# A change to a kernel

A Trainium2 kernel in Tile for eight cores. Each change is traced through the code before it is run; then its result is given, and at the end why.

## The inputs

From the reference program:

~~~python
kernel_name = 'mk_flamingo_gated_d1_seqx_r4_e060ec'
~~~

The reference program's inputs, by name, type and shape, before any split over the cores:

~~~text
x: bfloat16 [32, 128, 512]
ctx_512: bfloat16 [32, 128, 128]
g_xattn: bfloat16 [1]
g_ffn: bfloat16 [1]
L0_ffn_Wg1: bfloat16 [8, 512]
L0_ffn_Wg2: bfloat16 [8, 8]
L0_ffn_Wup: bfloat16 [8, 256, 512]
L0_ffn_bup: bfloat16 [8, 256]
L0_ffn_Wdown: bfloat16 [8, 512, 256]
L0_ffn_bdown: bfloat16 [8, 512]
~~~

## The kernel

This version passes the check below.

~~~python
import concourse.tile as tile
from concourse import bass, mybir
from concourse.libnrt import PhysicalAddress, get_dma_mask_from_physical
from concourse.masks import make_identity
from concourse.replica_groups import logical_to_physical_core_id
BF = mybir.dt.bfloat16
F32 = mybir.dt.float32
AF = mybir.ActivationFunctionType
ALU = mybir.AluOpType
AX = mybir.AxisListType
CORES = ("core_a", "core_b", "hbm")
GROUPS = [list(range(8))]
LO, HI = 1.0e-18, 1.0e18
def input_shard_spec():
    return {
        "x": (CORES, None, None),
        "ctx_512": (CORES, None, None),
        "L0_ffn_Wup": (CORES, None, None),
        "L0_ffn_Wdown": (CORES, None, None),
    }
def kernel(tc, ins, outs):
    nc = tc.nc
    x, ctx = ins["x"], ins["ctx_512"]
    out = outs[0]
    NB = 4
    with (
        tc.sbuf_pool(name="const", bufs=1) as cp,
        tc.sbuf_pool(name="work", bufs=2) as wp,
        tc.psum_pool(name="ps", bufs=1) as pp,
        tc.tile_pool(name="dram", bufs=1, space=bass.MemoryType.DRAM) as dp,
    ):
        def ps(shape, dt, tag, bufs):
            return pp.tile(shape, dt, name=tag, tag=tag, bufs=bufs)
        xt_all = cp.tile([128, NB, 512], BF, name="xt")
        xt = [xt_all[:, b, :] for b in range(NB)]
        ct = cp.tile([128, NB, 128], BF, name="ct")
        wu = cp.tile([128, 2, 512], BF, name="wu")
        wd = cp.tile([128, 4, 256], BF, name="wd")
        nc.sync.dma_start(out=xt[0], in_=x[0])
        nc.scalar.dma_start(out=ct[:], in_=ctx.rearrange("b s d -> s b d"))
        nc.sync.dma_start(out=xt[1], in_=x[1])
        nc.scalar.dma_start(out=wu[:], in_=ins["L0_ffn_Wup"][0].rearrange("(c p) d -> p c d", p=128))
        nc.sync.dma_start(out=wd[:], in_=ins["L0_ffn_Wdown"][0].rearrange("(c p) h -> p c h", p=128))
        nc.sync.dma_start(out=xt[2], in_=x[2])
        nc.sync.dma_start(out=xt[3], in_=x[3])
        bup_r = cp.tile([16, 128], BF, name="bup_r")
        wg1_r = cp.tile([8, 512], BF, name="wg1_r")
        w2 = cp.tile([128, 8, 8], BF, name="w2")
        bdn = cp.tile([8, 512], BF, name="bdn")
        bdx = cp.tile([128, 8, 512], BF, name="bdx")
        xb = [cp.tile([128, 512], F32, name=f"xb{b}") for b in range(2)]
        scs = [cp.tile([128, 2, 8], BF, name=f"scs{h}") for h in range(2)]
        sct = [cp.tile([128, 2, 8], F32, name=f"sct{h}") for h in range(2)]
        gx = cp.tile([128, 2], BF, name="gx")
        nc.sync.dma_start(out=gx[:, 0:1], in_=ins["g_xattn"][:].partition_broadcast(128))
        nc.sync.dma_start(out=gx[:, 1:2], in_=ins["g_ffn"][:].partition_broadcast(128))
        nc.sync.dma_start(out=bup_r[:], in_=ins["L0_ffn_bup"].rearrange("e (c p) -> (e c) p", p=128))
        nc.sync.dma_start(out=wg1_r[:], in_=ins["L0_ffn_Wg1"][:, :])
        nc.sync.dma_start(out=w2[:], in_=ins["L0_ffn_Wg2"][:, :].partition_broadcast(128))
        nc.sync.dma_start(out=bdn[:], in_=ins["L0_ffn_bdown"][:, :])
        me = nc.sync.partition_id()
        mh = cp.tile([128, 1], F32, name="mh")
        nc.gpsimd.memset(mh[:], -0.5)
        zero = cp.tile([128, 1], F32, name="zero")
        nc.gpsimd.memset(zero[:], 0.0)
        ident = cp.tile([128, 128], BF, name="ident")
        make_identity(nc, ident[:])
        ones = cp.tile([128, 1], F32, name="ones")
        mask = cp.tile([128, 8], F32, name="mask")
        vx = cp.tile([128, NB, 8, 17], BF, name="vx")
        tg = cp.tile([128, 2], F32, name="tg")
        sel = cp.tile([8, 8, 128], BF, name="sel")
        k8 = cp.tile([128, NB, 8], F32, name="k8")
        kTs = cp.tile([128, NB * 128], BF, name="kTs")
        kp = cp.tile([128, 8, NB, 128], BF, name="kp")
        rc = cp.tile([128, NB, 2, 16], F32, name="rc")
        x2_all = cp.tile([128, NB, 512], BF, name="x2")
        x2 = [x2_all[:, b, :] for b in range(NB)]
        qT_all = cp.tile([128, NB, 512], BF, name="qT")
        qT = [qT_all[:, b, :] for b in range(NB)]
        xT_all = cp.tile([128, 4, NB * 128], BF, name="xT")
        xT = [xT_all[:, :, h * 256:(h + 1) * 256] for h in range(2)]
        scT = [cp.tile([8, 256], BF, name=f"scT{h}") for h in range(2)]
        scD = [dp.tile([8, 256], BF, name=f"scD{h}") for h in range(2)]
        bc = [cp.tile([128, 8, 256], BF, name=f"bc{h}") for h in range(2)]
        h1a = cp.tile([128, 8, 2, 256], BF, name="h1a")
        h2 = [cp.tile([128, 16, 256], BF, name=f"h2{h}") for h in range(2)]
        eu = cp.tile([128, 8, 1024], BF, name="eu")
        ed = cp.tile([128, 8, 1024], BF, name="ed")
        mu = cp.tile([128, 1024], BF, name="mu")
        md = cp.tile([128, 1024], BF, name="md")
        zt = md[:, 0:512]
        PIECES = [(0, 0, 512), (1, 0, 512), (2, 0, 256), (2, 256, 512), (3, 0, 256), (3, 256, 512)]
        ev = [cp.tile([128, 8, hi - lo], BF, name=f"ev{i}") for i, (_, lo, hi) in enumerate(PIECES)]
        ym = [cp.tile([128, hi - lo], BF, name=f"ym{i}") for i, (_, lo, hi) in enumerate(PIECES)]
        bup = cp.tile([128, 16], F32, name="bup")
        wg1 = cp.tile([128, 32], BF, name="wg1")
        wuT = eu[:].rearrange("p e (c h) -> p e c h", c=4)
        wdT = ed[:].rearrange("p e (c o) -> p e c o", c=2)
        outv = out.rearrange("(r b) s d -> b s r d", b=NB)
        def stats_part(st, k, src):
            nc.vector.bn_stats(st[:, k, :], src)
        class Moments:
            def __init__(self, st):
                self.st = st
                self.mv = wp.tile([128, 2], F32, name="mv", bufs=4)
                self.rs = wp.tile([128, 1], F32, name="rs", bufs=4)
                self.ve = wp.tile([128, 1], F32, name="ve", bufs=4)
                self.steps = [self.aggregate, self.shift]
            def aggregate(self):
                nc.vector.bn_aggr(self.mv[:], self.st[:])
            def shift(self):
                nc.vector.tensor_scalar(self.ve[:], self.mv[:, 1:2], 1e-5, None, ALU.add)
                nc.gpsimd.tensor_tensor(self.rs[:], self.ve[:], mh[:], ALU.pow)
            def __iter__(self):
                return iter((self.mv, self.rs))
        def stats_end(st):
            m = Moments(st)
            m.aggregate()
            m.shift()
            return m
        def stats_start(src):
            st = wp.tile([128, 1, 6], F32, name="st", bufs=4)
            stats_part(st, 0, src)
            return Moments(st)
        def stats(src):
            st = wp.tile([128, 1, 6], F32, name="st", bufs=4)
            stats_part(st, 0, src)
            return stats_end(st)
        def center(b, ms):
            mv, rs = ms
            xn = wp.tile([128, 512], BF, name="xn", bufs=4)
            src = xt[b].rearrange("p (k g d) -> p k g d", g=4, d=16)
            dst = xn[:].rearrange("p (g k d) -> p k g d", g=4, d=16)
            if b < 2:
                nc.vector.tensor_scalar(dst, src, mv[:, 0:1], rs[:], ALU.subtract, ALU.mult)
            else:
                nm = wp.tile([128, 1], F32, name="nm")
                nc.gpsimd.tensor_scalar(nm[:], mv[:, 0:1], -1.0, None, ALU.mult)
                nc.gpsimd.tensor_scalar(dst, src, nm[:], rs[:], ALU.add, ALU.mult)
            return xn
        def turn(xn):
            pq = ps([128, 512], BF, "m", 2)
            for g in range(4):
                nc.tensor.transpose(pq[:, g * 128:(g + 1) * 128], xn[:, g * 128:(g + 1) * 128], ident[:])
            return pq
        def score(b, kv, pT):
            sp = ps([128, 512], F32, "s", 3)
            nc.tensor.matmul(sp[:], lhsT=kp[:, kv, b, :], rhs=qT[b], start=True, stop=True)
            nc.scalar.activation(pT[b][:, kv, :], sp[:], AF.Exp, scale=0.25)
        def pv(b, hf, pT):
            po = ps([128, 16, 17], F32, "o", 1)
            for kk in range(4):
                for g in range(4):
                    nc.tensor.matmul(po[:, kk * 4 + g, :], lhsT=pT[:, hf * 4 + kk, g * 128:(g + 1) * 128], rhs=vx[:, b, hf * 4 + kk, :], start=True, stop=True)
            return po
        st2 = [cp.tile([128, 2, 6], F32, name=f"st2{b}") for b in range(NB)]
        def mix(b, hf, po, t, eng=None):
            r = rc[:, b, hf, :]
            c = slice(hf * 256, (hf + 1) * 256)
            def scale():
                nc.vector.scalar_tensor_tensor(
                    t[:, c].rearrange("p (h d) -> p h d", d=16),
                    po[:, :, 0:16], tg[:, 0:1], r.unsqueeze(2).to_broadcast([128, 16, 16]), ALU.mult, ALU.mult)
            return [
                lambda: nc.vector.reciprocal(r, po[:, :, 16]),
                scale,
                lambda: (eng or nc.vector).tensor_tensor(x2[b][:, c], t[:, c], xt[b][:, c], ALU.add),
                lambda: stats_part(st2[b], hf, x2[b][:, c]),
            ]
        def weave(*lists):
            for i in range(max(map(len, lists))):
                for one in lists:
                    if i < len(one):
                        one[i]()
        def norm2(b, ms):
            mv, rs = ms
            xm = wp.tile([128, 512], BF, name="xm")
            nc.vector.tensor_scalar(xm[:], x2[b], mv[:, 0:1], rs[:], ALU.subtract, ALU.mult)
            return xm
        def put_xT(b, pq):
            o = (b % 2) * 128
            nc.vector.tensor_copy(xT[b // 2][:, :, o:o + 128], pq[:].rearrange("p (c t) -> p c t", c=4))
        def gate_z(h):
            pz = ps([128, 2, 8], F32, "m", 2)
            for j in range(2):
                for dc in range(4):
                    nc.tensor.matmul(pz[:, j, :], lhsT=xT[h][:, dc, j * 128:(j + 1) * 128], rhs=wg1[:, dc * 8:dc * 8 + 8], start=dc == 0, stop=dc == 3)
            th = wp.tile([128, 2, 8], F32, name="th")
            nc.scalar.activation(th[:], pz[:], AF.Tanh)
            return th
        def gate_logits(th):
            pr = wp.tile([128, 2, 8, 8], F32, name="pr")
            for j in range(2):
                nc.vector.tensor_tensor(pr[:, j, :, :], th[:, j, :].unsqueeze(1).to_broadcast([128, 8, 8]), w2[:], ALU.mult)
            lg = wp.tile([128, 2, 8], F32, name="lg")
            nc.vector.tensor_reduce(lg[:], pr[:], AX.X, ALU.add)
            return lg
        def gate_steps(h, lg, sc):
            t8 = wp.tile([128, 2, 8], F32, name="t8")
            lr = wp.tile([128, 2, 8], F32, name="lr")
            mm = wp.tile([128, 2], F32, name="mm")
            kk = k8[:, 2 * h:2 * h + 2, :]
            def best():
                for j in range(2):
                    nc.vector.max(t8[:, j, :], lg[:, j, :])
            def pair():
                nc.vector.tensor_copy(kk[:, :, 0:2], t8[:, :, 0:2])
                nc.vector.tensor_tensor(mm[:], t8[:, :, 0], t8[:, :, 1], ALU.add)
            def strike():
                for j in range(2):
                    nc.vector.match_replace(lr[:, j, :], kk[:, j, :], lg[:, j, :], -3.0e38)
            def squash():
                nc.vector.scalar_tensor_tensor(lg[:], mm[:].unsqueeze(2).to_broadcast([128, 2, 8]), -0.5, lg[:], ALU.mult, ALU.add)
                nc.scalar.activation(t8[:], lg[:], AF.Tanh)
                nc.vector.tensor_scalar(lr[:], lr[:], -1.0e38, 0.5, ALU.is_lt, ALU.mult)
            return [
                best, pair, strike, squash,
                lambda: nc.vector.scalar_tensor_tensor(sc[:], t8[:], 1.0, lr[:], ALU.add, ALU.mult),
            ]
        def gate_top(h, lg):
            sc = scs[h]
            for step in gate_steps(h, lg, sc):
                step()
            return sc
        def turn_scores(sc):
            pc = ps([8, 256], BF, "m", 2)
            for j in range(2):
                nc.tensor.transpose(pc[:, j * 128:(j + 1) * 128], sc[:, j, :], ident[:])
            return pc
        def put_scT(h, pc):
            nc.vector.tensor_copy(scT[h][:], pc[:])
        def gate_t(h, sc):
            put_scT(h, turn_scores(sc))
        def gate_spread(h, eng=nc.sync):
            eng.dma_start(out=scD[h][:], in_=scT[h][:])
            for lo in (0, 4):
                eng.dma_start(out=bc[h][:, lo:lo + 4, :], in_=scD[h][lo:lo + 4, :].partition_broadcast(128))
        def gate_bc(h):
            for e2 in range(4):
                pb = ps([128, 2, 256], F32, "m", 2)
                for j in range(2):
                    nc.tensor.matmul(pb[:, j, :], lhsT=sel[:, 2 * e2 + j, :], rhs=scT[h][:], start=True, stop=True)
                nc.vector.tensor_copy(bc[h][:, 2 * e2:2 * e2 + 2, :], pb[:])
        def up(h, e, tag):
            pu = ps([128, 2, 256], F32, tag, 3 if tag == "s" else 2)
            up_mm(pu, h, e)
            return pu
        def up_mm(pu, h, e, hcs=range(2), t=slice(0, 256)):
            for hc in hcs:
                for dc in range(4):
                    nc.tensor.matmul(pu[:, hc, t], lhsT=wuT[:, e, dc, hc * 128:(hc + 1) * 128], rhs=xT[h][:, dc, t], start=dc == 0, stop=dc == 3)
        def gated(h, e, h1):
            nc.vector.tensor_tensor(h2[h][:, 2 * e:2 * e + 2, :], h1[:], bc[h][:, e, :].unsqueeze(1).to_broadcast([128, 2, 256]), ALU.mult)
        def silu(h, e, pu):
            h1 = wp.tile([128, 2, 256], BF, name="h1", bufs=4) if h else h1a[:, e, :, :]
            for hc in range(2):
                k = 2 * e + hc
                nc.scalar.activation(h1[:, hc, :], pu[:, hc, :], AF.Silu, bias=bup[:, k:k + 1])
            if h:
                gated(h, e, h1)
        def down(i, tag, hooks={}):
            b, lo, hi = PIECES[i]
            o = (b % 2) * 128
            pd = ps([128, hi - lo], F32, tag, 3 if tag == "s" else 1)
            if b == 0:
                nc.tensor.matmul(pd[:], lhsT=scT[b // 2][:, o:o + 128], rhs=bdn[:, lo:hi], start=True, stop=False)
            for eh in range(16):
                nc.tensor.matmul(pd[:], lhsT=h2[b // 2][:, eh, o:o + 128], rhs=wdT[:, eh // 2, eh % 2, lo:hi], start=b > 0 and eh == 0, stop=eh == 15)
                if eh in hooks:
                    hooks[eh]()
            return pd
        def weigh(h):
            nc.vector.tensor_scalar(sct[h][:], scs[h][:], tg[:, 1:2], None, ALU.mult)
        def bias(b, *es):
            for e in es:
                nc.vector.scalar_tensor_tensor(xb[b % 2][:], bdx[:, e, :], sct[b // 2][:, b % 2, e:e + 1], xb[b % 2][:] if e else x2[b], ALU.mult, ALU.add)
        def emit(i, pd, cc):
            b, lo, hi = PIECES[i]
            nc.vector.scalar_tensor_tensor(ym[i][:], pd[:], tg[:, 1:2], (xb[b % 2] if b else x2[b])[:, lo:hi], ALU.mult, ALU.add)
            sem = cc.sems[2 + i]
            for arm in tc.SwitchCoreId([mybir.EngineType.Pool], n=128):
                rank = arm.logical % 8
                cores = [logical_to_physical_core_id(arm.logical - rank + r, arm.node_id_4) for r in range(8)]
                to = PhysicalAddress.from_phys(cores[0], node_id=arm.node_id_4)
                masks = [get_dma_mask_from_physical(c, cores[0]) for c in cores]
                if rank == 0:
                    cc.wait_inc(sem, sum(m.bit_count() for m in masks[1:]), acquire=[ev[i][:]])
                else:
                    cc.remote_dma(ev[i][:, rank, :], ym[i][:], remote_sem=sem, pid=to.pnc, routing_id=to.rid, dma_engine_mask=masks[rank])
            with tc.If(me == 0):
                nc.sync.dma_start(out=outv[b, :, 0, lo:hi], in_=ym[i][:])
                nc.sync.dma_start(out=outv[b, :, 1:8, lo:hi], in_=ev[i][:, 1:8, :])
        def shifted(b):
            def at(tile):
                return tile[:, bass.ds(b, 1), :].rearrange("p o f -> p (o f)")
            def key(kv):
                return kp[:, kv, bass.ds(b, 1), :].rearrange("p o t -> p (o t)")
            q = wp.tile([128, 512], BF, name="qs", bufs=1)
            nc.vector.tensor_copy(q[:], at(qT_all))
            nm = wp.tile([128, 4, 8], BF, name="nmx", bufs=1)
            mx = wp.tile([128, 4], F32, name="mx", bufs=2)
            for g in range(4):
                for hf in range(2):
                    sp = ps([128, 4, 128], F32, "m", 2)
                    nc.tensor.matmul(sp[:], lhsT=q[:, g * 128:(g + 1) * 128], rhs=kp[:, hf * 4:hf * 4 + 4, bass.ds(b, 1), :].rearrange("p k o t -> p (k o) t"), start=True, stop=True)
                    nc.vector.tensor_reduce(mx[:], sp[:], AX.X, ALU.max)
                    nc.vector.tensor_scalar(nm[:, g, hf * 4:hf * 4 + 4], mx[:], -1.0, None, ALU.mult)
            pm = ps([8, 512], BF, "m", 2)
            for g in range(4):
                nc.tensor.transpose(pm[:, g * 128:(g + 1) * 128], nm[:, g, :], ident[:])
            mT = wp.tile([8, 512], BF, name="mT", bufs=1)
            nc.vector.tensor_copy(mT[:], pm[:])
            pT = wp.tile([128, 8, 512], BF, name="pT", bufs=4)
            t = wp.tile([128, 512], BF, name="t", bufs=4)
            kc = wp.tile([128, 128], BF, name="kc", bufs=2)
            for kv in range(8):
                nc.vector.tensor_copy(kc[:], key(kv))
                sp = ps([128, 512], F32, "m", 2)
                nc.tensor.matmul(sp[:], lhsT=kc[:], rhs=q[:], start=True, stop=False)
                nc.tensor.matmul(sp[:], lhsT=sel[:, kv, :], rhs=mT[:], start=False, stop=True)
                nc.scalar.activation(pT[:, kv, :], sp[:], AF.Exp, scale=0.25)
            v = wp.tile([128, 8, 17], BF, name="vs", bufs=1)
            nc.vector.tensor_copy(v[:], vx[:, bass.ds(b, 1), :, :].rearrange("p o k d -> p (o k) d"))
            r = wp.tile([128, 16], F32, name="rs1", bufs=2)
            for hf in range(2):
                po = ps([128, 16, 17], F32, "o", 1)
                for kk in range(4):
                    for g in range(4):
                        nc.tensor.matmul(po[:, kk * 4 + g, :], lhsT=pT[:, hf * 4 + kk, g * 128:(g + 1) * 128], rhs=v[:, hf * 4 + kk, :], start=True, stop=True)
                nc.vector.reciprocal(r[:], po[:, :, 16])
                nc.vector.scalar_tensor_tensor(
                    t[:, hf * 256:(hf + 1) * 256].rearrange("p (h d) -> p h d", d=16),
                    po[:, :, 0:16], tg[:, 0:1], r[:].unsqueeze(2).to_broadcast([128, 16, 16]), ALU.mult, ALU.mult)
            nc.vector.tensor_tensor(t[:], t[:], at(xt_all), ALU.add)
            nc.vector.tensor_copy(at(x2_all), t[:])
            mv, rs = stats(t[:])
            xm = wp.tile([128, 512], BF, name="xm")
            nc.vector.tensor_scalar(xm[:], t[:], mv[:, 0:1], rs[:], ALU.subtract, ALU.mult)
            pq = turn(xm)
            nc.vector.tensor_copy(xT_all[:, :, bass.ds(b * 128, 128)], pq[:].rearrange("p (c t) -> p c t", c=4))
        ENG = {mybir.EngineType.Activation, mybir.EngineType.PE, mybir.EngineType.DVE, mybir.EngineType.Pool}
        with (
            tc.collective(
                replica_groups=GROUPS, shared_outs=[eu[:], ed[:]] + [e[:] for e in ev], sems=2 + len(PIECES)
            ) as cc,
            tc.manual_schedule(engines=ENG),
        ):
            pT = [wp.tile([128, 8, 512], BF, name="pT", bufs=4) for b in range(NB)]
            t = [wp.tile([128, 512], BF, name="t", bufs=4) for b in range(NB)]
            def scores(b, *kvs):
                for kv in kvs:
                    score(b, kv, pT)
            def attend(b, hf, eng=None):
                return mix(b, hf, pv(b, hf, pT[b]), t[b], eng)
            def keys(kv, eng):
                o = kp[:, kv, :, :].rearrange("p b t -> p (b t)")
                if eng is nc.gpsimd:
                    eng.tensor_scalar(o, kTs[:], zero[:], mask[:, kv:kv + 1], ALU.add, ALU.mult)
                elif eng is nc.scalar:
                    eng.activation(o, kTs[:], AF.Copy, scale=mask[:, kv:kv + 1])
                else:
                    eng.tensor_scalar(o, kTs[:], mask[:, kv:kv + 1], None, ALU.mult)
            nc.vector.memset(zt, 0.0)
            nc.vector.memset(ones[:], 1.0)
            nc.vector.memset(vx[:, :, :, 16:17], 1.0)
            pz = ps([128, 512], F32, "o", 1)
            def warm(n):
                for _ in range(n):
                    nc.tensor.matmul(pz[:], lhsT=zt[:, 0:128], rhs=zt, start=True, stop=True)
            warm(6)
            nc.vector.tensor_reduce(mask[:], ident[:].rearrange("p (k d) -> p k d", d=16), AX.X, ALU.add)
            l0 = stats(xt[0])
            nc.gpsimd.memset(k8[:], 3.0e38)
            pk = ps([128, 512], BF, "m", 2)
            for b in range(NB):
                nc.tensor.transpose(pk[:, b * 128:(b + 1) * 128], ct[:, b, :], ident[:])
            warm(1)
            nc.scalar.copy(kTs[:], pk[:])
            keys(1, nc.scalar)
            keys(2, nc.scalar)
            nc.gpsimd.tensor_copy(vx[:, :, :, 0:16], ct[:].rearrange("p b (k d) -> p b k d", d=16))
            for kv in range(5, 8):
                keys(kv, nc.gpsimd)
            pq = turn(center(0, l0))
            keys(0, nc.vector)
            keys(3, nc.vector)
            nc.vector.tensor_copy(qT[0], pq[:])
            l1 = stats_start(xt[1])
            pw = ps([128, 4, 2, 128], BF, "u", 2)
            for dc in range(4):
                for hc in range(2):
                    nc.tensor.transpose(pw[:, dc, hc, :], wu[:, hc, dc * 128:(dc + 1) * 128], ident[:])
            keys(4, nc.vector)
            l1.aggregate()
            l1.shift()
            nc.vector.tensor_copy(mu[:], pw[:].rearrange("p a b c -> p (a b c)"))
            cc.remote_dma_broadcast_einops(eu[:], mu[:], remote_sem=cc.sems[0], repeat="R p f -> S p R f")
            l2 = stats_start(xt[2])
            xn = center(1, l1)
            scores(0, 0, 1, 2)
            pw = ps([128, 2, 4, 128], BF, "u", 2)
            def turn_wd(hc):
                for oc in range(4):
                    nc.tensor.transpose(pw[:, hc, oc, :], wd[:, oc, hc * 128:(hc + 1) * 128], ident[:])
            turn_wd(0)
            scores(0, 3)
            turn_wd(1)
            l2.aggregate()
            l2.shift()
            xn2 = center(2, l2)
            nc.vector.tensor_copy(md[:], pw[:].rearrange("p a b c -> p (a b c)"))
            scores(0, 4, 5)
            nc.scalar.activation(tg[:], gx[:], AF.Tanh)
            pq = turn(xn)
            scores(0, 6)
            nc.vector.tensor_copy(qT[1], pq[:])
            m00 = attend(0, 0)
            scores(0, 7)
            m00[0]()
            m00[1]()
            pws = ps([128, 1024], BF, "m", 2)
            nc.tensor.transpose(pws[:, 0:16], bup_r[:], ident[0:16, 0:16])
            for dc in range(4):
                nc.tensor.transpose(pws[:, 16 + dc * 8:24 + dc * 8], wg1_r[:, dc * 128:(dc + 1) * 128], ident[0:8, 0:8])
            l3 = stats_start(xt[3])
            m00[2]()
            l3.aggregate()
            m00[3]()
            l3.shift()
            scores(1, 0, 1, 2)
            xn3 = center(3, l3)
            cc.remote_dma_broadcast_einops(ed[:], md[:], remote_sem=cc.sems[1], repeat="R p f -> S p R f")
            pq = turn(xn2)
            nc.vector.tensor_copy(qT[2], pq[:])
            m01 = attend(0, 1)
            m01[0]()
            nc.vector.tensor_copy(bup[:], pws[:, 0:16])
            scores(1, 3)
            m01[1]()
            nc.vector.tensor_copy(wg1[:], pws[:, 16:48])
            scores(1, 4)
            m01[2]()
            scores(1, 5)
            m01[3]()
            n0 = Moments(st2[0])
            n0.aggregate()
            scores(1, 6)
            n0.shift()
            scores(1, 7)
            pq = turn(xn3)
            nc.vector.tensor_copy(qT[3], pq[:])
            scores(2, 0, 1)
            m10 = attend(1, 0)
            m10[0]()
            xm0 = norm2(0, n0)
            scores(2, 2)
            pq0 = turn(xm0)
            m10[1]()
            put_xT(0, pq0)
            m10[2]()
            scores(2, 3)
            cc.wait_inc(cc.sems[0], 16, acquire=[eu[:]])
            pus = [ps([128, 2, 256], F32, "u", 2)]
            half = [slice(0, 128), slice(128, 256)]
            m11 = attend(1, 1)
            m10[3]()
            m11[0]()
            up_mm(pus[0], 0, 0, [0], half[0])
            scores(2, 4)
            m11[1]()
            up_mm(pus[0], 0, 0, [1], half[0])
            scores(2, 5)
            m11[2]()
            scores(2, 6)
            m11[3]()
            n1 = stats_end(st2[1])
            pus.append(ps([128, 2, 256], F32, "u", 2))
            m20 = attend(2, 0, nc.gpsimd)
            m20[0]()
            scores(2, 7)
            m20[1]()
            xm1 = norm2(1, n1)
            m20[2]()
            scores(3, 0, 1)
            up_mm(pus[1], 0, 1, [0], half[0])
            scores(3, 2)
            up_mm(pus[1], 0, 1, [1], half[0])
            pq1 = turn(xm1)
            put_xT(1, pq1)
            m20[3]()
            scores(3, 3)
            m21 = attend(2, 1)
            weave(m21)
            n2 = Moments(st2[2])
            scores(3, 4)
            nc.gpsimd.tensor_copy(sel[:], ident[0:8, 0:8].unsqueeze(2).to_broadcast([8, 8, 128]))
            nc.gpsimd.memset(bdx[0:1, 0, 0:1], 0.0)
            nc.sync.dma_start(out=bdx[:], in_=ins["L0_ffn_bdown"][:, :].partition_broadcast(128))
            th = gate_z(0)
            n2.aggregate()
            scores(3, 5, 6, 7)
            lg = gate_logits(th)
            n2.shift()
            up_mm(pus[0], 0, 0, [0], half[1])
            up_mm(pus[0], 0, 0, [1], half[1])
            sc = scs[0]
            steps = gate_steps(0, lg, sc)
            for step in steps[:4]:
                step()
            m30 = attend(3, 0)
            m30[0]()
            up_mm(pus[1], 0, 1, [0], half[1])
            m30[1]()
            steps[4]()
            up_mm(pus[1], 0, 1, [1], half[1])
            m30[2]()
            pus.append(up(0, 2, "s"))
            pus.append(ps([128, 2, 256], F32, "s", 3))
            up_mm(pus[3], 0, 3, [0])
            pc = turn_scores(sc)
            up_mm(pus[3], 0, 3, [1])
            put_scT(0, pc)
            gate_spread(0)
            xm2 = norm2(2, n2)
            m31 = attend(3, 1)
            m30[3]()
            m31[0]()
            for step in m31[1:]:
                step()
            n3 = Moments(st2[3])
            pq2 = turn(xm2)
            pus.append(up(0, 4, "s"))
            rr = rc[:].rearrange("p b f h -> p (b f h)")
            lo = wp.tile([128, 2], F32, name="lo", bufs=1)
            bad = wp.tile([128, 1], F32, name="bad", bufs=1)
            n3.aggregate()
            nc.vector.tensor_reduce(lo[:, 0:1], rr, AX.X, ALU.min)
            n3.shift()
            nc.vector.tensor_reduce(lo[:, 1:2], rr, AX.X, ALU.max)
            nc.vector.tensor_scalar(lo[:, 0:1], lo[:, 0:1], LO, None, ALU.is_lt)
            nc.vector.scalar_tensor_tensor(bad[:], lo[:, 1:2], HI, lo[:, 0:1], ALU.is_gt, ALU.add)
            xm3 = norm2(3, n3)
            put_xT(2, pq2)
            silu(0, 0, pus[0])
            pus.append(up(0, 5, "u"))
            silu(0, 1, pus[1])
            pus.append(up(0, 6, "u"))
            pf = ps([1, 1], F32, "m", 2)
            nc.tensor.matmul(pf[:], lhsT=bad[:], rhs=ones[:], start=True, stop=True)
            flag = wp.tile([1, 1], mybir.dt.int32, name="flag", bufs=1)
            nc.vector.tensor_copy(flag[:], pf[:])
            put_xT(3, turn(xm3))
            silu(0, 2, pus[2])
            pus.append(up(0, 7, "s"))
            for e in range(3, 6):
                silu(0, e, pus[e])
            cc.wait_inc(cc.sems[1], 16, acquire=[ed[:]])
            rv = nc.values_load(flag[0:1, 0:1], engines=tuple(ENG) + (mybir.EngineType.SP,), min_val=0, max_val=256)
            with tc.If(rv != 0):
                with tc.For_i(0, NB) as b:
                    shifted(b)
                gate_t(0, gate_top(0, gate_logits(gate_z(0))))
                gate_bc(0)
                with tc.For_i(0, 6) as e:
                    w = wp.tile([128, 4, 256], BF, name="wcur", bufs=1)
                    nc.vector.tensor_copy(w[:], eu[:, bass.ds(e, 1), :].rearrange("p o (c h) -> p (o c) h", c=4))
                    pu = ps([128, 2, 256], F32, "m", 2)
                    h1 = wp.tile([128, 2, 256], BF, name="h1", bufs=4)
                    for hc in range(2):
                        for dc in range(4):
                            nc.tensor.matmul(pu[:, hc, :], lhsT=w[:, dc, hc * 128:(hc + 1) * 128], rhs=xT[0][:, dc, :], start=dc == 0, stop=dc == 3)
                        nc.vector.tensor_scalar(h1[:, hc, :], pu[:, hc, :], bup[:, bass.ds(e * 2 + hc, 1)], None, ALU.add)
                    nc.scalar.activation(h1a[:, bass.ds(e, 1), :, :].rearrange("p o c t -> p (o c) t"), h1[:], AF.Silu)
                for e in range(6, 8):
                    up_mm(pus[e], 0, e)
            for e in range(6):
                gated(0, e, h1a[:, e, :, :])
            for e in range(6, 8):
                silu(0, e, pus[e])
                gated(0, e, h1a[:, e, :, :])
            ths = []
            pd0 = down(0, "o", {
                3: lambda: ths.append(gate_z(1)),
                10: lambda: ths.append(gate_top(1, gate_logits(ths[0]))),
            })
            weigh(0)
            bias(1, 0, 1)
            emit(0, pd0, cc)
            pd1 = down(1, "s", {2: lambda: gate_t(1, ths[1])})
            gate_spread(1, nc.scalar)
            bias(1, *range(2, 8))
            emit(1, pd1, cc)
            weigh(1)
            bias(2, 0, 1)
            for e in range(8):
                silu(1, e, up(1, e, "us"[e % 2]))
                if e < 6:
                    bias(2, e + 2)
            bias(3, 0, 1)
            emit(2, down(2, "o"), cc)
            bias(3, 2, 3)
            emit(3, down(3, "s"), cc)
            bias(3, *range(4, 8))
            for i in range(4, len(PIECES)):
                emit(i, down(i, "s"), cc)
~~~

## The check

Each version is built for the chip and then run in the instruction-level simulator with its race detector on. The run must end, and the outputs must be finite and agree with the reference within bounds. A version can fail by a data race, a semaphore race, a deadlock, NaN or inf, wrong values, a read of memory that it has not written, or a refusal by the build. The simulator fills memory that was never written with NaN and refuses most reads of bytes that still belong to an earlier tile. Tile gives a tile its slot at its first write; tiles of one tag take their slots in the order in which the code first writes them, while other ready work may be reordered; a deadlock over slots is found when the kernel is built.

## Change 1, to the kernel above

~~~diff
--- before.py
+++ after.py
@@ -48,7 +48,7 @@
         w2 = cp.tile([128, 8, 8], BF, name="w2")
         bdn = cp.tile([8, 512], BF, name="bdn")
         bdx = cp.tile([128, 8, 512], BF, name="bdx")
-        xb = [cp.tile([128, 512], F32, name=f"xb{b}") for b in range(2)]
+        xb = [cp.tile([128, 512], F32, name=f"xb{b}") for b in range(3)]
         scs = [cp.tile([128, 2, 8], BF, name=f"scs{h}") for h in range(2)]
         sct = [cp.tile([128, 2, 8], F32, name=f"sct{h}") for h in range(2)]
         gx = cp.tile([128, 2], BF, name="gx")
@@ -274,10 +274,10 @@
             nc.vector.tensor_scalar(sct[h][:], scs[h][:], tg[:, 1:2], None, ALU.mult)
         def bias(b, *es):
             for e in es:
-                nc.vector.scalar_tensor_tensor(xb[b % 2][:], bdx[:, e, :], sct[b // 2][:, b % 2, e:e + 1], xb[b % 2][:] if e else x2[b], ALU.mult, ALU.add)
+                nc.vector.scalar_tensor_tensor(xb[b % 3][:], bdx[:, e, :], sct[b // 2][:, b % 2, e:e + 1], xb[b % 3][:] if e else x2[b], ALU.mult, ALU.add)
         def emit(i, pd, cc):
             b, lo, hi = PIECES[i]
-            nc.vector.scalar_tensor_tensor(ym[i][:], pd[:], tg[:, 1:2], (xb[b % 2] if b else x2[b])[:, lo:hi], ALU.mult, ALU.add)
+            nc.vector.scalar_tensor_tensor(ym[i][:], pd[:], tg[:, 1:2], (xb[b % 3] if b else x2[b])[:, lo:hi], ALU.mult, ALU.add)
             sem = cc.sems[2 + i]
             for arm in tc.SwitchCoreId([mybir.EngineType.Pool], n=128):
                 rank = arm.logical % 8
@@ -584,6 +584,11 @@
                 3: lambda: ths.append(gate_z(1)),
                 10: lambda: ths.append(gate_top(1, gate_logits(ths[0]))),
             })
+            weigh(1)
+            for e in range(8):
+                p = h1a[:, e, :, :].rearrange("p c t -> p (c t)")
+                nc.scalar.activation(p, bdx[:, e, :], AF.Copy, scale=sct[1][:, 1, e:e + 1])
+                nc.gpsimd.tensor_tensor(xb[0][:], p, xb[0][:] if e else x2[3], ALU.add)
             weigh(0)
             bias(1, 0, 1)
             emit(0, pd0, cc)
@@ -591,16 +596,11 @@
             gate_spread(1, nc.scalar)
             bias(1, *range(2, 8))
             emit(1, pd1, cc)
-            weigh(1)
-            bias(2, 0, 1)
             for e in range(8):
                 silu(1, e, up(1, e, "us"[e % 2]))
-                if e < 6:
-                    bias(2, e + 2)
-            bias(3, 0, 1)
+                if e % 2 == 0:
+                    bias(2, e // 2)
+            bias(2, *range(4, 8))
             emit(2, down(2, "o"), cc)
-            bias(3, 2, 3)
-            emit(3, down(3, "s"), cc)
-            bias(3, *range(4, 8))
-            for i in range(4, len(PIECES)):
+            for i in range(3, len(PIECES)):
                 emit(i, down(i, "s"), cc)
~~~

### Trace

**1. The diff, hunk by hunk.**
- `xb`: list of `[128, 512]` F32 tiles in pool `const` (bufs=1) goes from 2 names to 3.
- `bias`, `emit`: index `b % 2` becomes `b % 3` for `xb`; `sct[b // 2][:, b % 2, ...]` keeps its index.
- After `pd0`: `weigh(1)` moves up. A loop of 8 runs a ScalarE Copy from `bdx` into `h1a`, then a GpSimd add into `xb[0]`.
- Tail: the old `weigh(1)` and every `bias(3, ...)` go. `bias(2, ...)` is spread over even `e` and finished after the loop. `emit(3)` joins the last loop. No semaphore, PSUM tag or shape changes.

**2. Which `xb` serves which block.** With `% 3`, b=1 uses `xb[1]`, b=2 uses `xb[2]`, b=3 uses `xb[0]`. For b=0, `emit` still reads `x2[0]`, and `down(0)` adds the bias through `bdn`. The new loop names `xb[0]` directly, which is where `emit(4)` and `emit(5)` (b=3) read. The names agree.

**3. Is `sct[1]` ready for the early loop?** `weigh(1)` reads `scs[1]` and `tg`. `gate_top(1, ...)` writes `scs[1]` in hook 10 of `down(0, ...)`, traced before `weigh(1)`. Its input `ths[0]` comes from hook 3. For b=3, `bias` would have read `sct[1][:, 1, e:e + 1]`, and the new line reads exactly that. VectorE runs the writer of `sct[1]` before ScalarE reads it, through a tracked tile dependency.

**4. Is `h1a` free as scratch?** `silu(0, e, ...)` and the `If` body write it, and `gated(0, e, h1a[:, e, :, :])` reads it for all e=0..7 before `down(0)`. After that `silu(1, ...)` takes `h1` from `wp`, since `h` is true. So the Copy overwrites dead data, and the write-after-read against VectorE is on one tile that Tile tracks. The rearranged `p` is `[128, 512]`, contiguous, the same shape as `bdx[:, e, :]`.

**5. Trips of the loop.**
- e=0: `p = bdx0 * sct`, then `xb[0] = p + x2[3]`. `x2[3]` is the final residual, rewritten by `shifted` if the flag branch ran.
- e=4: `xb[0] = p4 + xb[0]`.
- e=7 ends the sum.

Each e has its own `h1a` row, so ScalarE may run ahead of GpSimd without overwriting. The in-place GpSimd add uses the same partitions in every trip, hence the same core for each partition. The one extra error is the bf16 rounding of each product, about 2^-9 of a bias term, before an F32 sum that ends in a bf16 `ym`. That does not look like wrong values.

**6. Operand legality.** ScalarE Copy with a `[128,1]` F32 scale is the form `keys(1, nc.scalar)` already uses. Its operands are SBUF and its output is a 2-byte SBUF tile. The GpSimd add has only SBUF operands, so the Trainium skill's PSUM page, which bars GpSimd from PSUM, is not touched. Its inputs are bf16 and F32 with F32 out. The skill's exact integer form does not apply, and the ordinary path computes in fp32.

**7. Could the Pool queue block?** The eight adds precede `emit(0)` on Pool. They wait on ScalarE Copies, which wait on `weigh(1)` on VectorE, which waits on `gate_top(1)`. That uses ScalarE's Tanh (issued earlier on ScalarE) and PE matmuls inside `down(0)`. Nothing there waits on Pool's `emit` waits. On rank 0, `cc.wait_inc(sem, ...)` waits for the other cores' sends, each of which follows those cores' own adds. No cycle forms.

**8. The `bias(2)` spread.** Even e = 0, 2, 4, 6 gives `bias(2, 0)`, `(2, 1)`, `(2, 2)`, `(2, 3)`; then `bias(2, *range(4, 8))` runs before `emit(2, ...)`. All eight terms land once, and e=0 seeds from `x2[2]`. `emit(3)` reads columns 256:512 of the same full `xb[2]`. For b=1, `weigh(0)` still precedes `bias(1, 0, 1)`, and range 2..7 precedes `emit(1)`. Pieces 0..5 are each emitted once. Values are complete.

**9. Space: does a third `xb` fit?** It adds 512*4 = 2048 bytes per partition. The pools `const` and `work` are open together, so both count. Bytes per partition, tiles padded to 32:
- xt 4096, ct 1024, wu 2048, wd 2048, bup_r 256, wg1_r 1024, w2 128, bdn 1024, bdx 8192: 19840.
- xb 3*2048 = 6144: 25984.
- scs 64, sct 128, gx, mh, zero, ones, mask, tg 192 together, ident 256, vx 1088: 27712.
- sel 2048, k8 128, kTs 1024, kp 8192, rc 512: 39616.
- x2, qT, xT 12288, scT 1024, bc 8192, h1a 8192, h2 16384: 85696.
- eu and ed 32768, mu and md 4096: 122560.
- ev 2048 columns * 8 * 2 = 32768, ym 4096: 159424.
- bup 64, wg1 64, st2 256: 159808.

For `work`:
- mv, rs, ve, st 512; xn 4096; nm 64; xm 2048; th 128; pr 1024; lg, t8, lr 384; mm 64; h1 4096: 12416.
- qs 1024, nmx 64, mx 64, mT 1024, pT 4*8192 = 32768, t 4096, kc 512, vs 288, rs1 128: 52384.
- lo, bad, flag 96, wcur 2048: 54528.

Total after: 159808 + 54528 = 214336. Total before: 212288.

**10. The limit.** The Trainium skill's SBUF page gives 224 KiB active less 16 KiB of DMA-descriptor scratch on trn2, about 208 KiB, i.e. 212992 bytes. Before the change, 212288 leaves 704 bytes, consistent with a passing build. After it, 214336 is 1344 over.

**11. Does padding decide it?** Dropping the padding removes 200 bytes from `const` (gx, mh, zero, ones 28 each; tg 24; st2 64) and 584 from `work`: 784 in all. Unpadded, the total is 213552, still 560 over. No tile leaves in exchange: `h1a` was already allocated, and all `work` tags remain, those in the `If` branch included. The third `xb` has its own name and is written by `bias(2, ...)` while `xb[0]` and `xb[1]` hold live data. The excess therefore stands, subject to the page's "about".

**12. Forecast.** The dataflow closes. Its riskiest access, the reuse of `h1a`, is closed by the loop of `gated(0, e, ...)` that ends before `down(0)`. The space sum does not close: 2048 bytes are added where some 704 to 1488 remained. Allocation comes before any simulated run, so a refusal for lack of SBUF is the first fault met. The residual doubt is the exact usable size.

Verdict before the run: the build refuses it (chance of passing: 27 in 100).

### Result

The version was refused by the build.

~~~text
ValueError: Not enough space for pool "work" with 53.25 kb per partition, max_allocated=0 in MemoryType.SB. There was 51.78125 kb per partition left
Pool allocated at kernel.py:34
~~~

## Trying a fix

Steps 9 and 10 found this fault. Step 9's 54528 bytes are the message's 53.25 kb for "work"; the third `xb` leaves 51.78125 kb, 1504 bytes too few. The four `xn` slots need only be two, since `turn` reads each tile before its slot returns.

~~~diff
--- before.py
+++ after.py
@@ -130,5 +130,5 @@
         def center(b, ms):
             mv, rs = ms
-            xn = wp.tile([128, 512], BF, name="xn", bufs=4)
+            xn = wp.tile([128, 512], BF, name="xn", bufs=2)
             src = xt[b].rearrange("p (k g d) -> p k g d", g=4, d=16)
             dst = xn[:].rearrange("p (g k d) -> p k g d", g=4, d=16)
~~~

Two slots of 1024 bytes go, so "work" asks for 51.25 kb against 51.78125 kb left. The new risk is slot reuse: `center(2, l2)` follows the first `turn`, and `center(3, l3)` follows `turn(xn)`, so each waits only on earlier reads and no deadlock arises. The early sum keeps its own `xb[0]`. A hidden fault in the `h1a` scratch or the GpSimd adds remains possible but looks unlikely. Chance of passing: 88 in 100.

The patched version passed the check.

The run confirms that two `xn` slots suffice: the build now fits and the outputs agree with the reference, though the patched version was not run on a chip. The patch cures the fault for the check and keeps the whole change. It gives up two spare slots, so `center(2, l2)` and `center(3, l3)` now wait for earlier `turn` reads. Folding `xb[2]` into `xb[1]`, dead after `emit(1, pd1, cc)`, is an untested alternative.

## Why change 1 failed

A `bufs=1` pool gives every name its own bytes, unless names share a `tag=` or overlap through `offset=`, and pools open together share one partition's SBUF, so a tile dead by the tail still counts. The Trainium skill's SBUF page sets the budget at about 208 KiB. Before the change two `xb` tiles left 55072 bytes for `work`, 544 to spare; a third takes 2048.

On a chip. The build refuses this version, so no program exists and nothing reaches a chip.

The trace in hindsight. The forecast was right, by the right cause. Steps 9 and 10 decided it; the padded `work` sum holds, so step 11's unpadded case falls away.

Step 10: "leaves 704 bytes" and "1344 over" are false; the message gives 544 and 1504, because 53024 bytes were left, 160 fewer than 212992 less the 159808 counted for `const`. Step 12's "some 704 to 1488 remained" is likewise 544.

Step 11: "while `xb[0]` and `xb[1]` hold live data" is false for `xb[1]`: `emit(1, pd1, cc)`, its last reader, precedes `bias(2, 0)`.

Step 6: "Its inputs are bf16 and F32" is false at e=0, where `p` and `x2[3]` are both bf16; the build's verdict does not turn on it.

Step 7: "`cc.wait_inc(sem, ...)` waits" is false: it only declares a count, and the later reads of `ev[i]` wait.

The patched version again leaves 544 bytes, since the two `xn` slots given up equal the third `xb` in size.

To carry over. When a change adds a tile under a new name (with no shared `tag=` or overlap through `offset=`) or a slot to an SBUF pool, count it once for each of its `bufs`, add up all pools open together in padded bytes, and treat a margin of a few hundred bytes against the "about 208 KiB" figure as uncertain in size. Look for a dead tile or a spare slot of the same size before counting new space.
